# A change to a kernel

A Trainium2 kernel in raw Bass. Each change is traced through the code before it is run; then its result is given, and at the end why.

## The inputs

The reference program's inputs, by name, type and shape:

~~~text
x: float32 [8, 64, 512]
ctx_1024: float32 [8, 1601, 512]
mask_SxS2_ik0: int32 [64, 1601]
L0_xattn_Wq: float32 [512, 512]
L0_xattn_Wk: float32 [512, 512]
L0_xattn_Wv: float32 [512, 512]
L0_xattn_gru_wih: float32 [1536, 512]
L0_xattn_gru_whh: float32 [1536, 512]
L0_xattn_gru_bih: float32 [1536]
L0_xattn_gru_bhh: float32 [1536]
L0_xattn_slot_norm_w: float32 [512]
L0_xattn_input_norm_w: float32 [512]
L0_attn_ln_w: float32 [512]
L0_attn_ln_b: float32 [512]
L0_attn_A_log: float32 [512, 16]
L0_attn_B_mat: float32 [512, 16]
L0_attn_C_mat: float32 [512, 16]
L0_attn_D_vec: float32 [512]
L0_attn_out_w: float32 [512, 512]
L0_attn_out_b: float32 [512]
L0_attn_ln2_w: float32 [512]
L0_attn_ln2_b: float32 [512]
L0_attn_ffn1_w: float32 [2048, 512]
L0_attn_ffn1_b: float32 [2048]
L0_attn_ffn2_w: float32 [512, 2048]
L0_attn_ffn2_b: float32 [512]
L0_ffn_conv_w: float32 [512, 512, 3]
L0_ffn_conv_b: float32 [512]
L0_ffn_wqkv: float32 [1536, 512]
L0_ffn_bqkv: float32 [1536]
L0_ffn_wo: float32 [512, 512]
L0_ffn_bo: float32 [512]
L0_ffn_ln1_g: float32 [512]
L0_ffn_ln1_b: float32 [512]
L0_ffn_gate_w: float32 [512, 8]
L0_ffn_gate_b: float32 [8]
L0_ffn_w1: float32 [8, 512, 2048]
L0_ffn_b1: float32 [8, 2048]
L0_ffn_w2: float32 [8, 2048, 512]
L0_ffn_b2: float32 [8, 512]
L0_ffn_ln2_g: float32 [512]
L0_ffn_ln2_b: float32 [512]
L1_xattn_Wq: float32 [512, 512]
L1_xattn_bq: float32 [512]
L1_xattn_Wk: float32 [512, 512]
L1_xattn_bk: float32 [512]
L1_xattn_Wv: float32 [512, 512]
L1_xattn_bv: float32 [512]
L1_xattn_Wo: float32 [512, 512]
L1_xattn_bo: float32 [512]
L1_attn_Wq: float32 [512, 512]
L1_attn_bq: float32 [512]
L1_attn_Wk: float32 [512, 512]
L1_attn_bk: float32 [512]
L1_attn_Wv: float32 [512, 512]
L1_attn_bv: float32 [512]
L1_attn_Wo: float32 [512, 512]
L1_attn_bo: float32 [512]
L1_ffn_router_w: float32 [512, 8]
L1_ffn_w1: float32 [8, 512, 2048]
L1_ffn_w2: float32 [8, 2048, 512]
~~~

## The kernel

This version passes the check below. Parts that the changes do not touch are left out, as marked.

~~~python
import numpy as np
import concourse.bass as bass
from concourse import mybir
from contextlib import ExitStack, contextmanager
FP32, BF16, I32 = mybir.dt.float32, mybir.dt.bfloat16, mybir.dt.int32
FP32R = mybir.dt.float32r
ALU, ACT, AX = mybir.AluOpType, mybir.ActivationFunctionType, mybir.AxisListType
B, S, D = 8, 64, 512
T = B * S
P = 128
KC = D // P
M = 1601
MT = -(-M // P)
# ... lines 14 to 18 left out
E_, F = 8, 2048
# ... lines 20 to 22 left out
RING = 4
# ... lines 24 to 36 left out
VAT, _n = {}, 0
for _k, _w in VECS:
    VAT[_k] = _n
    _n += _w
NVEC = _n
# ... lines 42 to 47 left out
SQ = ["ident", "ones_d", "ones", "blockmask", "causal", "earlier", "rot"]
class Marks:
    def __init__(self):
        self.at, self.per = {}, {}
class Steps:
# ... lines 53 to 55 left out
    def load(self, key, name=None, by=16):
        self.count[key] = self.count.get(key, 0) + by
        if name:
            self.new.at[name] = (key, self.count[key], self.inside)
        return self.sems[key], by
    def step(self, name=None, by=1):
        return self.load(self.own_key, name, by)
    def same(self, name, other=None):
        self.new.at[name] = self.new.at[other] if other else (self.own_key, self.count[self.own_key], self.inside)
    def done(self, name, back=0):
        key, n, loop = self.marks.at.get(name, (self.own_key, 1, None))
        per, reps = self.marks.per.get((loop, key), (0, 1))
        if loop is None:
            return self.sems[key], n
        if loop == self.inside:
            assert n - per * back >= 0, (name, n, per)
            return self.sems[key], n - per * back + self.i * per
        return self.sems[key], n + per * (reps - 1)
    def last(self, *names, back=0):
        last = {}
        for name in names:
            key, n, _ = self.marks.at.get(name, (self.own_key, 1, None))
            if n >= last.get(key, (0, None))[0]:
                last[key] = n, name
        return [self.done(name, back) for _, name in last.values()]
    def ahead(self, name, key, loop):
        self.new.at[name] = (key, self.count[key], loop)
    def own(self):
        n = self.count.get(self.own_key, 0)
        if self.inside is not None:
            n = n + self.i * self.marks.per.get((self.inside, self.own_key), (0, 1))[0]
        return self.sems[self.own_key], n
    @contextmanager
    def loop(self, eng, name, reps):
        before = dict(self.count)
        with eng.Fori(0, reps) as i:
            self.i, self.inside = i, name
            yield i
        self.i, self.inside = None, None
        for key, n in list(self.count.items()):
            per = n - before.get(key, 0)
            if per:
# ... lines 98 to 104 stand in the diff
def build(nc, marks, new, t, stages=(1, 2, 3, 4, 5, 6)):
    ctx = ExitStack()
    with ctx:
        address = {}
# ... lines 109 to 113 left out
        X = sb("X", [P, KC, T])
        TS = [sb(f"T{k}", [P, KC, T]) for k in range(6)]
        ring = [sb(f"ring{s}", [P, KC, D]) for s in range(RING)]
        RA, RB, RC = (sb(n, [P, MT * D]) for n in ("RA", "RB", "RC"))
# ... lines 118 to 126 left out
        C = {n: sq[:, k, :] for k, n in enumerate(SQ)}
        vec = sb("vec", [P, NVEC])
        rows = sb("rows", [P, NROW])
        gw = sb("gw", [P, 2, KC, E_])
# ... lines 131 to 134 left out
        rstd = sb("rstd", [P, T])
# ... lines 136 to 142 left out
        ring_part = [part(f"W_part{s}", f"ring{s}") for s in range(RING)]
        WH = [part("W_high0", "RB", 2), part("W_high1", "RC", 2), part("W_high2", "RA", 2)]
        XH, XL = part("X_high", "T4"), part("X_low", "T5")
# ... lines 146 to 149 left out
        assert address["T5"] == address["T4"] + 4 * KC * T and address["T1"] == address["T0"] + 4 * KC * T
        GH = [part("G_high0", "RA", 0), part("G_high1", "RA", 1)]
        SLH, SLL = part("state_high", "RA", 2), part("state_low", "T1")
        SNH, SNL = part("update_high", "T5"), part("update_low", "PTs")
# ... lines 154 to 159 stand in the diff
        def v(name, c=0):
            k = VAT[name] + c
            return vec[:, k:k + 1]
        def row(name, n):
# ... lines 164 to 166 left out
        def bank(k, n=512):
            return PS[:, k, 0:n]
        EXPERT = ["a0", "a1", "b0", "a2", "b1", "a3", "b2", "b3"]
# ... lines 170 to 183 left out
        if 6 in stages:
            order += [("s6.moe", None)]
        slot, before, place = {}, {}, 0
        last = [None] * RING
# ... lines 188 to 197 stand in the diff
                last[place % RING] = name
                place += 1
        before_wk_high = before.get("s4.wo")
        if 4 in stages:
# ... lines 202 to 204 left out
        def wt(name):
            return ring[slot[name]]
# ... lines 207 to 216 left out
        bank_reader = {}
        def linear_pe(pe, at, tag, terms, banks, outs, after=(), chunks=None):
# ... lines 219 to 236 left out
        def linear_out(act, at, tag, banks, outs, op):
            for n, oc in enumerate(outs):
                act.wait_ge(*at.done(f"{tag}.{oc}"))
                op(bank(banks[n % len(banks)]), oc).then_inc(*at.step(f"{tag}.{oc}.out"))
# ... lines 241 to 247 stand in the diff
            for c in range(KC):
                pe.wait_ge(*at.done(f"{tag}.square.{c}"))
                mm = pe.matmul(bank(6), C["ones_d"], squared[:, c, :], start=(c == 0), stop=(c == KC - 1))
            mm.then_inc(*at.step(f"{tag}.var"))
            bank_reader[6] = f"{tag}.root"
        def token_sums(pe, at, done, x, ready, cols):
            for c in range(KC):
                if c < len(ready):
                    pe.wait_ge(*at.done(ready[c]))
# ... lines 257 to 264 left out
        def spread_pe(pe, at, done, ready, x, k0):
            pe.wait_ge(*at.done(ready))
            for u in range(NTG):
                r = slice(u * HD, (u + 1) * HD)
                mm = pe.matmul(PS[:, k0 + u, 3 * P:4 * P], C["ident"][r, u * HD:u * HD + 1].broadcast_to([HD, P]), x[r, :], start=True, stop=True)
            mm.then_inc(*at.step(done))
        def norm_mean(pe, at, tag, x, after, k0=0):
            if bank_reader.get(6):
                pe.wait_ge(*at.done(bank_reader[6]))
            token_sums(pe, at, f"{tag}.mean", x, after, slice(0, P))
            for k in range(k0, k0 + NTG):
                if k != 6 and bank_reader.get(k):
                    pe.wait_ge(*at.done(bank_reader[k]))
            spread_pe(pe, at, f"{tag}.mean.all", f"{tag}.mean.out", MEAN, k0)
        def norm_squares(pe, at, tag, squared):
# ... lines 280 to 287 stand in the diff
            norm_squares(pe, at, tag, TS[5])
            norm_scale(pe, at, tag)
        def norm_root(act, at, tag, eps):
            act.wait_ge(*at.done(f"{tag}.var"))
            act.activation(RSTD, PS[:, 6, P:2 * P], ACT.Sqrt, bias=v(eps)).then_inc(*at.step(f"{tag}.root"))
        def norm_act(act, at, tag, eps, xc):
            act.activation(unread[:, :], C["ident"][:, 0:1], ACT.Sqrt).then_inc(*at.step())
            for c in range(KC):
# ... lines 296 to 309 stand in the diff
                    op = dve.scalar_tensor_tensor(out=by_group(y[:, c, :]), in0=by_group(xc[:, c, :]), scalar=v(w, c), in1=spread(k0),
                                                    op0=ALU.mult, op1=ALU.mult)
                else:
                    op = dve.tensor_tensor(by_group(y[:, c, :]), by_group(xc[:, c, :]), spread(k0), ALU.mult)
                op.then_inc(*at.step(f"{tag}.done.{c}"))
                if b:
# ... lines 316 to 321 stand in the diff
            pe.matmul(ps, a, xl, start=False, stop=False)
            return pe.matmul(ps, b, xh, start=False, stop=stop)
        SL, SN, UP, RG, ZG = TS[0], TS[1], TS[2], TS[3], TS[4]
# ... lines 325 to 334 left out
        GRU = [("whh0", "r", 0, True, False), ("whh2", "gh", 4, True, True), ("wih0", "r", 0, False, True),
# ... lines 336 to 407 left out
        def s1_pe(pe, at):
# ... lines 409 to 444 left out
            for it in range(3):
# ... lines 446 to 514 left out
                def recurrent(k):
                    w, tag, banks, first, last = GRU[k]
                    xh, xl, ready = (SLH, SLL, "state") if w[:3] == "whh" else (SNH, SNL, "update")
# ... lines 518 to 561 left out
        def s1_act(act, at):
# ... lines 563 to 565 left out
            def merged_out(j, kcs):
                g = GATES[j]
                for kc in kcs:
# ... lines 569 to 571 left out
                    act.activation(SPARE[j][kc], bank(MBANK[j][kc]).rearrange("p (c k) -> p c k", c=KC), ACT.Copy,
                                   scale=v("in_w", kc)).then_inc(*at.step(f"s1.m{g}.{kc}.out"))
# ... lines 574 to 585 left out
            def root(b):
# ... lines 587 to 598 left out
            for it in range(3):
# ... lines 600 to 632 left out
                def high(k):
                    w = f"{L}.{GRU[k][0]}"
                    act.wait_ge(*at.done(w))
                    if k >= 2:
                        act.wait_ge(*at.done(f"{L}.{GRU[k - 2][0]}.used"))
                    act.activation(GH[k % 2][:, :, :], wt(w)[:, :, :], ACT.Copy).then_inc(*at.step(w + ".high"))
# ... lines 639 to 714 left out
        def s1_dve(dve, at):
# ... lines 716 to 741 left out
            for it in range(3):
# ... lines 743 to 792 left out
                def low(k):
# ... lines 794 to 839 left out
                for c in range(KC):
                    dve.wait_ge(*at.own())
                    dve.wait_ge(*at.done(f"{L}.gx.{c}"))
                    dve.tensor_tensor(UP[:, c, :], UP[:, c, :], bank(c), ALU.add).then_inc(*at.step(f"{L}.pre.{c}"))
                    at.same(f"{L}.gx.{c}.out", f"{L}.pre.{c}")
                low(5)
                for c in range(KC):
                    dve.wait_ge(*at.done(f"{L}.n.{c}"))
                    dve.tensor_tensor(RG[:, c, :], SL[:, c, :], UP[:, c, :], ALU.subtract).then_inc(*at.step())
                for c in range(KC):
                    dve.wait_ge(*at.done(f"{L}.z.{c}.out"))
                    dve.wait_ge(*at.own())
                    dve.tensor_tensor(RG[:, c, :], RG[:, c, :], ZG[:, c, :], ALU.mult).then_inc(*at.step())
                dve.wait_ge(*at.done(f"{L}.z.3"))
                dve.wait_ge(*at.own())
                for c in range(KC):
                    dve.tensor_tensor(SL[:, c, :], UP[:, c, :], RG[:, c, :], ALU.add).then_inc(*at.step(f"{L}.sl.{c}"))
                at.same(f"{L}.sl")
            dve.wait_ge(*at.own())
            for c in range(KC):
                dve.tensor_tensor(X[:, c, :], X[:, c, :], SL[:, c, :], ALU.add).then_inc(*at.step(f"x1.{c}"))
# ... lines 861 to 874 stand in the diff
                at.same(w(k) + ".used", f"{tag}.h{s}.3")
# ... lines 876 to 883 stand in the diff
                        mm = triple(pe, bank(4 + oc), high_at(k), w(k), c, oc, HH[s % 2][:, c, :], HL[s % 2][:, c, :],
# ... lines 885 to 890 stand in the diff
                    at.same(f"{tag}.Y{s}", f"{tag}.y3")
# ... lines 892 to 952 stand in the diff
        def FFN(k):
            return f"s2.ffn{1 if EXPERT[k][0] == 'a' else 2}_{EXPERT[k][1]}"
        def s2_pool(pool, at):
            pool.wait_ge(*at.done("s2.decay"))
            pool.tensor_tensor(pw[:, 0], abc[:, 1], abc[:, 2], ALU.mult).then_inc(*at.step())
# ... lines 958 to 967 stand in the diff
                    pe.wait_ge(*at.done(bank_reader[c]))
                y = bank(c).rearrange("p (b s) -> p b s", b=B)
                for j in range(S):
# ... lines 971 to 974 left out
                        mm.then_inc(*at.step(f"s2.lags.{c}.{j // LAGS}"))
                bank_reader[c] = "s2.silu"
            linear_pe(pe, at, "s2.out", [("s2.out", Y2)], (0, 1, 2, 3), range(KC), ["s2.silu"])
# ... lines 978 to 991 stand in the diff
                n = pe_from[c] * S
                act.activation(Y2[:, c, n:T], bank(c)[:, n:T], ACT.Silu).then_inc(*at.step())
# ... lines 994 to 1009 stand in the diff
                for c, b0, b1 in dve_shares:
# ... lines 1011 to 1027 stand in the diff
                dve.scalar_tensor_tensor(out=X[:, c, :], in0=bank(4 + c), scalar=v("ffn2_b", c), in1=X[:, c, :],
                                             op0=ALU.add, op1=ALU.add).then_inc(*at.step(f"s2.ffn.y{c}.out"))
            at.same("x2", "s2.ffn.y3.out")
        KBD = [RB4[0], RB4[1]]
        PT = RC4[1]
        probs = [x.rearrange("p c (h k) -> p (c h) k", k=P) for x in (RC4[0], RA4[0])]
# ... lines 1034 to 1038 left out
        def attn_pool(pool, at, tag, K, ready):
# ... lines 1040 to 1042 left out
            for due in at.last(*ready):
                pool.wait_ge(*due)
# ... lines 1045 to 1146 left out
        def values_pe(pe, at, tag, w, x, banks):
            for tt in range(T // P):
# ... lines 1149 to 1155 left out
                mm.then_inc(*at.step(f"{tag}.{tt}"))
                bank_reader[k] = f"{tag}.{tt}.out"
            at.same(w + ".used", f"{tag}.3")
        def values_dve(dve, at, tag, V, bias, banks):
            for tt in range(T // P):
                dve.wait_ge(*at.done(f"{tag}.{tt}"))
# ... lines 1162 to 1191 stand in the diff
                dve.tensor_tensor(ga, ps, row("gate_b", E_).unsqueeze(1).broadcast_to([P, 4, E_]), ALU.add).then_inc(*at.step(f"{tag}.logits.out"))
            else:
                dve.tensor_copy(ga, ps).then_inc(*at.step(f"{tag}.logits.out"))
            dve.wait_ge(*at.own())
            dve.tensor_reduce(gst[:, 0:4], ga, AX.X, ALU.max).then_inc(*at.step())
            dve.wait_ge(*at.own())
            dve.tensor_tensor(ga, ga, bc(gst[:, 0:4]), ALU.subtract).then_inc(*at.step(f"{tag}.sub"))
            dve.wait_ge(*at.done(f"{tag}.exp"))
            dve.tensor_reduce(gst[:, 4:8], ga, AX.X, ALU.add).then_inc(*at.step())
            dve.wait_ge(*at.own())
            dve.reciprocal(gst[:, 4:8], gst[:, 4:8]).then_inc(*at.step())
            dve.wait_ge(*at.own())
            dve.tensor_tensor(ga, ga, bc(gst[:, 4:8]), ALU.mult).then_inc(*at.step(f"{tag}.probs"))
        def s3_pool(pool, at):
            if 2 in stages:
                pool.wait_ge(*at.done("x2"))
# ... lines 1208 to 1215 stand in the diff
                pe.wait_ge(*due)
            for oc in range(KC):
                if bank_reader.get(oc):
# ... lines 1219 to 1230 left out
            linear_pe(pe, at, "s3.q", [("s3.wq", X3)], (4, 5, 6, 7), range(KC), cv)
            linear_pe(pe, at, "s3.k", [("s3.wk", X3)], (0, 1, 2, 3), range(KC))
            values_pe(pe, at, "s3.v", "s3.wv", X3, (4, 5, 6, 7))
# ... lines 1234 to 1257 stand in the diff
            linear_out(act, at, "s3.cv", (0, 1, 2, 3), range(KC), lambda ps, c: act.activation(X3[:, c, :], ps, ACT.Identity, bias=v("conv_b", c)))
# ... lines 1259 to 1274 stand in the diff
            dve.wait_ge(*at.own())
            dve.tensor_copy(XPAD[:, :, :, 1:S + 1].rearrange("p c b s -> p (c b) s"),
# ... lines 1277 to 1304 stand in the diff
            dve.wait_ge(*at.own())
            norm_dve(dve, at, "s3.ln2", X3, acc, w="ln2_g", b="ln2b3", xc=X3)
            dve.wait_ge(*at.own())
            for c in range(KC):
                dve.tensor_tensor(X[:, c, :], X[:, c, :], acc[:, c, :], ALU.add).then_inc(*at.step(f"x3.{c}"))
# ... lines 1310 to 1326 left out
        SCALE = HD ** -0.5
# ... lines 1328 to 1479 left out
        def s4_act(act, at):
# ... lines 1481 to 1506 left out
            def turn_out(b, s):
                to, of = turn_wait(act, at, b, s)
# ... lines 1509 to 1520 left out
        def s4_dve(dve, at):
# ... lines 1522 to 1534 left out
            def maxima(b, g, h, q):
# ... lines 1536 to 1540 left out
                dve.tensor_tensor_reduce(out=prob[2 * a + q][:, cols].rearrange("p (j m) -> p j m", m=MB),
                                         in0=PS[:, 2 * q:2 * q + 2, 0:MB], in1=maskneg[:, cols].rearrange("p (j m) -> p j m", m=MB),
                                         scale=-SCALE, scalar=least4[a][q][:, 0:1] if h else 3e38, op0=ALU.add, op1=ALU.min,
# ... lines 1544 to 1559 left out
            def turn_out(b, s):
                to, of = turn_wait(dve, at, b, s)
# ... lines 1562 to 1802 left out
        def _(sync):
            at = Steps(sems, "out_stored", marks, new)
            for dst, src in ((X[:, :, :], t["x"]), (sq[:, :, :], t["squares"]), (vec[:, :], t["vecs"])):
                sync.dma_start(dst, src).then_inc(*at.load("x_loaded", "x"))
            for name, tile in order:
                if tile == "made":
                    for dst, src in ((rows[:, :], t["rows"]), (gw[:, :, :, :], t["gates"]), (misc[:, 256:448].rearrange("p (a b) -> p a b", a=3), t["abc"])):
                        sync.dma_start(dst, src).then_inc(*at.load("consts_loaded", "consts"))
                    at.same("abc", "consts")
                    continue
                if tile is not None:
                    if before[name]:
                        sync.wait_ge(*at.done(before[name] + ".used"))
                    if before[name] == "s1.0.G":
                        sync.wait_ge(*at.done("s1.G.stored"))
                    source = t["tiles"][tile] if isinstance(tile, int) else scratch[("s1.G", "s1.m0", "s1.m1", "s1.m2").index(tile)]
                    if not isinstance(tile, int):
                        sync.wait_ge(*at.done(f"{tile}.stored"))
# ... lines 1821 to 1834 stand in the diff
                        sync.dma_start(wt6(n), t["experts6"][0, n]).then_inc(*at.load(home6[n][1]))
                        at.ahead(f"s6.w{n}", home6[n][1], "s6.loop")
                    with at.loop(sync, "s6.loop", E_ // 2 - 1) as i:
                        for n in range(AHEAD6, 2 * AHEAD6):
                            sync.wait_ge(*at.done(f"s6.w{n - AHEAD6}.used"))
                            sync.dma_start(wt6(n), t["experts6"][i, n]).then_inc(*at.load(home6[n % AHEAD6][1], f"s6.w{n}"))
                        for n in range(AHEAD6):
                            sync.wait_ge(*at.done(f"s6.w{n + AHEAD6}.used"))
                            sync.dma_start(wt6(n), t["experts6"][i + 1, n]).then_inc(*at.load(home6[n][1]))
                    for n in range(AHEAD6, 2 * AHEAD6):
                        sync.wait_ge(*at.done(f"s6.w{n - AHEAD6}.used"))
                        sync.dma_start(wt6(n), t["experts6"][E_ // 2 - 1, n]).then_inc(*at.load(home6[n % AHEAD6][1]))
            sync.wait_ge(*at.done(f"x{max(stages)}"))
            sync.dma_start(t["out"], X[:, :, :]).then_inc(*at.load("out_stored", "stored"))
            sync.wait_ge(sems["out_stored"], 16)
        @block.gpsimd
        def _(pool):
            at = Steps(sems, "pool_done", marks, new)
# ... lines 1853 to 1878 left out
            at = Steps(sems, "vector_done", marks, new)
            dve.wait_ge(*at.done("x"))
            dve.tensor_copy(idb[:, :], C["ident"]).then_inc(*at.step("idb", AHEAD))
# ... lines 1882 to 1887 left out
def layout(i):
# ... lines 1889 to 1904 left out
    src = dict(slot_w=g + "slot_norm_w", in_w=g + "input_norm_w", bih=g + "gru_bih", bhh=g + "gru_bhh", ln_w=a0 + "ln_w",
               ln_b=a0 + "ln_b", D=a0 + "D_vec", out_b=a0 + "out_b", ln2_w=a0 + "ln2_w", ln2_b=a0 + "ln2_b",
               ffn1_b=a0 + "ffn1_b", ffn2_b=a0 + "ffn2_b", conv_b=f0 + "conv_b", bqkv=f0 + "bqkv", bo3=f0 + "bo",
               ln1_g=f0 + "ln1_g", ln1_b=f0 + "ln1_b", ln2_g=f0 + "ln2_g", ln2b3=f0 + "ln2_b", b1=f0 + "b1", b2=f0 + "b2",
# ... lines 1909 to 1915 left out
    gates = np.stack([f(f0 + "gate_w").reshape(KC, P, E_), f("L1_ffn_router_w").reshape(KC, P, E_)]).transpose(2, 0, 1, 3)
# ... lines 1917 to 1953 left out
~~~

## The check

Each version is built for the chip and then run in the instruction-level simulator with its race detector on. The run must end, and the outputs must be finite and agree with the reference within bounds. A version can fail by a data race, a semaphore race, a deadlock, NaN or inf, wrong values, a read of memory that it has not written, or a refusal by the build. The simulator fills memory that was never written with NaN and refuses most reads of bytes that still belong to an earlier tile.

## Change 1, to the kernel above

~~~diff
--- before.py
+++ after.py
@@ -98,7 +98,7 @@
                 self.new.per[name, key] = (per, reps)
                 self.count[key] = n + per * (reps - 1)
 def sem_names():
-    return (["tensor_done", "scalar_done", "vector_done", "pool_done", "x_loaded", "consts_loaded", "G_stored", "merged_stored0", "merged_stored1", "merged_stored2", "mask_loaded", "out_stored"]
+    return (["tensor_done", "scalar_done", "vector_done", "pool_done", "x_loaded", "consts_loaded", "G_stored", "merged_stored0", "merged_stored1", "merged_stored2", "mask_loaded", "out_stored", "gates_stored", "gates_spread"]
             + [f"weights_loaded{s}" for s in range(RING)]
             + [f"spare_loaded{s}" for s in range(4)]
             + [f"ctxT_loaded{u}{h}" for u in (0, 1) for h in (0, 1)] + [f"ctxN_loaded{u}{h}" for u in (0, 1) for h in (0, 1)])
@@ -154,6 +154,7 @@
         SQ1 = nc.alloc_sbuf_tensor_at("squares1", [P, KC, T], FP32, offset=address["PTs"])
         unused3 = nc.alloc_sbuf_tensor_at("unused", [P, 3, D], BF16, offset=address["maskneg"])
         unused = [unused3[:, k, :] for k in range(3)]
+        gates_out = nc.dram_tensor("gates_of_tokens", (E_, T), FP32).ap()
         scratch = [nc.dram_tensor(f"merged{k}", (P, KC, D), FP32).ap() for k in range(4)]
         QB = PR[:, 1, 0:KC * P].rearrange("p (c k) -> p c k", c=KC)
         PS = ctx.enter_context(nc.psum_tensor("PS", [P, 8, 512], FP32))
@@ -188,10 +189,11 @@
         for name, tile in order:
             if tile is None:
                 place = -(-place // RING) * RING
-                before[name] = [x for x in last if x]
-                for k, x in enumerate(EXPERT if name == "s3.moe" else ()):
-                    slot[f"{name}.{x}"] = k % RING
-                    last[k % RING] = f"{name}.{x}"
+                for k in range(len(EXPERT) * E_ if name == "s3.moe" else 0):
+                    tag = f"{name}{k // 8}.{EXPERT[k % 8]}"
+                    slot[tag] = k % RING
+                    before[tag] = last[k % RING]
+                    last[k % RING] = tag
             else:
                 slot[name] = place % RING
                 before[name] = last[place % RING]
@@ -241,7 +243,7 @@
         def chunk_steps(name, suffix=""):
             return [f"{name}{c}{suffix}" for c in range(KC)]
         NTG = T // P
-        MEAN, RSTD = rstd[:, 0:P], rstd[:, P:2 * P]
+        MEAN, RSTD, RSTD2 = (rstd[:, k * P:(k + 1) * P] for k in range(3))
         def norm_var(pe, at, tag, squared):
             if bank_reader.get(6):
                 pe.wait_ge(*at.done(bank_reader[6]))
@@ -280,8 +282,7 @@
             token_sums(pe, at, f"{tag}.var", squared, [f"{tag}.square.{c}" for c in range(KC)], slice(P, 2 * P))
             bank_reader[6] = f"{tag}.root"
         def norm_scale(pe, at, tag, k0=0):
-            pe.wait_ge(*at.done(f"{tag}.centred.{KC - 1}"))
-            spread_pe(pe, at, f"{tag}.scale", f"{tag}.inverse", RSTD, k0)
+            spread_pe(pe, at, f"{tag}.scale", f"{tag}.inverse", RSTD2 if tag == "s2.ln1" else RSTD, k0)
             bank_reader.update({k0 + u: f"{tag}.done" for u in range(NTG)})
         def norm_pe(pe, at, tag, x, after):
             norm_mean(pe, at, tag, x, after)
@@ -296,14 +297,16 @@
                 act.wait_ge(*at.done(f"{tag}.centred.{c}"))
                 act.activation(TS[5][:, c, :], xc[:, c, :], ACT.Square).then_inc(*at.step(f"{tag}.square.{c}"))
             norm_root(act, at, tag, eps)
-        def norm_dve(dve, at, tag, x, y, w=None, b=None, xc=None, k0=0):
+        def norm_centre(dve, at, tag, x, xc, k0=0):
             dve.wait_ge(*at.done(f"{tag}.mean"))
             dve.tensor_copy(MEAN, PS[:, 6, 0:P]).then_inc(*at.step(f"{tag}.mean.out"))
             dve.wait_ge(*at.done(f"{tag}.mean.all"))
             for c in range(KC):
                 dve.tensor_tensor(by_group(xc[:, c, :]), by_group(x[:, c, :]), spread(k0), ALU.subtract).then_inc(*at.step(f"{tag}.centred.{c}"))
+        def norm_inverse(dve, at, tag):
             dve.wait_ge(*at.done(f"{tag}.root"))
             dve.reciprocal(RSTD, RSTD).then_inc(*at.step(f"{tag}.inverse"))
+        def norm_apply(dve, at, tag, xc, y, w=None, b=None, k0=0):
             dve.wait_ge(*at.done(f"{tag}.scale"))
             for c in range(KC):
                 if w:
@@ -316,6 +319,10 @@
                     dve.wait_ge(*at.own())
                     dve.tensor_scalar(y[:, c, :], y[:, c, :], v(b, c), None, ALU.add).then_inc(*at.step(f"{tag}.done.{c}"))
             at.same(f"{tag}.done")
+        def norm_dve(dve, at, tag, x, y, w=None, b=None, xc=None, k0=0):
+            norm_centre(dve, at, tag, x, xc, k0)
+            norm_inverse(dve, at, tag)
+            norm_apply(dve, at, tag, xc, y, w, b, k0)
         def triple(pe, ps, high, w, c, oc, xh, xl, start, stop):
             a, b = high[:, c, oc * P:(oc + 1) * P], ring_part[slot[w]][:, c, oc * P:(oc + 1) * P]
             pe.matmul(ps, a, xh, start=start, stop=False)
@@ -861,14 +868,14 @@
             at.same("x1")
         def high_at(k):
             return WH[2] if k == 0 else WH[k % 2]
-        def expert_pe(pe, at, tag, w, inloop):
+        def expert_pe(pe, at, tag, w, ahead=None, between=None):
             def hidden(s, k):
                 pe.wait_ge(*at.done(w(k) + ".low"))
                 for oc in range(KC):
                     if s:
                         pe.wait_ge(*at.done(f"{tag}.h{s - 1}.{oc}.out"))
-                    elif inloop:
-                        pe.wait_ge(*at.done(f"{tag}.h3.{oc}.out", back=1))
+                    elif ahead:
+                        pe.wait_ge(*at.done(f"{ahead}.h3.{oc}.out"))
                     for c in range(KC):
                         mm = triple(pe, bank(oc), high_at(k), w(k), c, oc, XH[:, c, :], XL[:, c, :], c == 0, c == KC - 1)
                     mm.then_inc(*at.step(f"{tag}.h{s}.{oc}"))
@@ -876,8 +883,8 @@
             def output(s, k):
                 pe.wait_ge(*at.done(w(k) + ".low"))
                 for oc in range(KC):
-                    if s == 0 and inloop:
-                        pe.wait_ge(*at.done(f"{tag}.y{oc}.out", back=1))
+                    if s == 0 and bank_reader.get(4 + oc):
+                        pe.wait_ge(*at.done(bank_reader[4 + oc]))
                     for c in range(KC):
                         if oc == 0:
                             pe.wait_ge(*at.done(f"{tag}.h{s}.{c}.low"))
@@ -885,6 +892,7 @@
                                     s == 0 and c == 0, s == FS - 1 and c == KC - 1)
                     if s == FS - 1:
                         mm.then_inc(*at.step(f"{tag}.y{oc}"))
+                        bank_reader[4 + oc] = f"{tag}.y{oc}.out"
                 if s < FS - 1:
                     mm.then_inc(*at.step(f"{tag}.Y{s}"))
                 else:
@@ -892,61 +900,66 @@
                 at.same(w(k) + ".used", f"{tag}.Y{s}")
             for k, x in enumerate(EXPERT):
                 (hidden if x[0] == "a" else output)(int(x[1]), k)
-        def first_high_act(act, at, w):
-            act.wait_ge(*at.done(w(0)))
-            act.activation(high_at(0)[:, :, :], wt(w(0))[:, :, :], ACT.Copy).then_inc(*at.step(w(0) + ".high"))
-        def expert_act(act, at, tag, w, func, bias, raw, inloop):
-            def high(k):
-                act.wait_ge(*at.done(w(k)))
-                if k >= 3:
-                    act.wait_ge(*at.done(w(k - 2) + ".used"))
-                elif inloop:
-                    act.wait_ge(*at.done(w((0, 7, 6)[k]) + ".used", back=1))
-                act.activation(high_at(k)[:, :, :], wt(w(k))[:, :, :], ACT.Copy).then_inc(*at.step(w(k) + ".high"))
-            if inloop:
-                high(0)
+                if between and k in between:
+                    between[k]()
+            bank_reader.update({k: f"{tag}.h3.{k}.out" for k in range(4)})
+        def expert_high(act, at, w, k, ahead=None):
+            act.wait_ge(*at.done(w(k)))
+            if k >= 3:
+                act.wait_ge(*at.done(w(k - 2) + ".used"))
+            elif ahead:
+                act.wait_ge(*at.done(ahead((0, 7, 6)[k]) + ".used"))
+            act.activation(high_at(k)[:, :, :], wt(w(k))[:, :, :], ACT.Copy).then_inc(*at.step(w(k) + ".high"))
+        def expert_low(eng, at, w, k):
+            eng.wait_ge(*at.done(w(k) + ".high"))
+            eng.tensor_tensor(ring_part[slot[w(k)]][:, :, :], wt(w(k))[:, :, :], high_at(k)[:, :, :].bitcast(FP32),
+                              ALU.subtract).then_inc(*at.step(w(k) + ".low"))
+        def expert_act(act, at, tag, w, func, bias, raw, made, ahead=None, w_ahead=None, between=None):
             for k, x in enumerate(EXPERT):
-                if k + 1 < len(EXPERT):
-                    high(k + 1)
+                for n in range(k, k + 2):
+                    if n == made and n < len(EXPERT):
+                        expert_high(act, at, w, n, w_ahead)
+                        made += 1
                 if x[0] != "a":
+                    if between and k in between:
+                        between[k]()
                     continue
                 s = int(x[1])
                 if s >= 2:
                     act.wait_ge(*at.done(f"{tag}.Y{s - 2}"))
-                elif inloop:
-                    act.wait_ge(*at.done(f"{tag}.Y{s + 2}", back=1))
+                elif ahead:
+                    act.wait_ge(*at.done(f"{ahead}.Y{s + 2}"))
                 for oc in range(KC):
                     act.wait_ge(*at.done(f"{tag}.h{s}.{oc}"))
                     if s:
                         act.wait_ge(*at.done(f"{tag}.h{s - 1}.{oc}.low"))
-                    elif inloop:
-                        act.wait_ge(*at.done(f"{tag}.h3.{oc}.low", back=1))
+                    elif ahead:
+                        act.wait_ge(*at.done(f"{ahead}.h3.{oc}.low"))
                     act.activation(raw[:, oc, :], bank(oc), func, bias=bias(4 * s + oc)).then_inc(*at.step())
                     act.activation(HH[s % 2][:, oc, :], bank(oc), func, bias=bias(4 * s + oc)).then_inc(*at.step(f"{tag}.h{s}.{oc}.out"))
-        def first_low_pool(pool, at, w):
-            pool.wait_ge(*at.done(w(0) + ".high"))
-            pool.tensor_tensor(ring_part[slot[w(0)]][:, :, :], wt(w(0))[:, :, :], high_at(0)[:, :, :].bitcast(FP32),
-                               ALU.subtract).then_inc(*at.step(w(0) + ".low"))
-        def expert_dve(dve, at, tag, w, raw):
+                if between and k in between:
+                    between[k]()
+        def expert_dve(dve, at, tag, w, raw, made, between=None):
             for k, x in enumerate(EXPERT):
-                if k + 1 < len(EXPERT):
-                    dve.wait_ge(*at.done(w(k + 1) + ".high"))
-                    dve.tensor_tensor(ring_part[slot[w(k + 1)]][:, :, :], wt(w(k + 1))[:, :, :], high_at(k + 1)[:, :, :].bitcast(FP32),
-                                      ALU.subtract).then_inc(*at.step(w(k + 1) + ".low"))
+                if k + 1 < len(EXPERT) and k + 1 >= made:
+                    expert_low(dve, at, w, k + 1)
                 if x[0] == "a":
                     s = int(x[1])
                     for oc in range(KC):
                         dve.wait_ge(*at.done(f"{tag}.h{s}.{oc}.out"))
                         dve.tensor_tensor(HL[s % 2][:, oc, :], raw[:, oc, :], HH[s % 2][:, oc, :].bitcast(FP32),
                                           ALU.subtract).then_inc(*at.step(f"{tag}.h{s}.{oc}.low"))
-        def split_act(act, at, tag, x, ready):
+                if between and k in between:
+                    between[k]()
+        def split_act(act, at, tag, x, ready, b):
             for c in range(KC):
                 act.wait_ge(*at.done(f"{ready}.{c}"))
-                act.activation(XH[:, c, :], x[:, c, :], ACT.Copy).then_inc(*at.step(f"{tag}.high{c}"))
-        def split_dve(dve, at, tag, x):
+                act.activation(XH[:, c, :], x[:, c, :], ACT.Identity, bias=v(b, c)).then_inc(*at.step(f"{tag}.high{c}"))
+        def split_dve(dve, at, tag, x, b):
             for c in range(KC):
                 dve.wait_ge(*at.done(f"{tag}.high{c}"))
-                dve.tensor_tensor(XL[:, c, :], x[:, c, :], XH[:, c, :].bitcast(FP32), ALU.subtract).then_inc(*at.step(f"{tag}.split"))
+                dve.scalar_tensor_tensor(out=XL[:, c, :], in0=x[:, c, :], scalar=v(b, c), in1=XH[:, c, :].bitcast(FP32),
+                                         op0=ALU.add, op1=ALU.subtract).then_inc(*at.step(f"{tag}.split"))
         abc = misc[:, 256:448].rearrange("p (a c n) -> p a c n", a=3, c=KC)
         R2, N2, Y2 = TS[0], TS[1], TS[2]
         xn, y = (a[:, :, :].rearrange("p c (b s) -> p c b s", b=B) for a in (N2, Y2))
@@ -958,10 +971,16 @@
             for j in range(1, S):
                 pool.wait_ge(*at.own())
                 pool.tensor_tensor(pw[:, j], pw[:, j - 1], abc[:, 0], ALU.mult).then_inc(*at.step("s2.powers"))
-            first_low_pool(pool, at, FFN)
+            expert_low(pool, at, FFN, 0)
         def s2_pe(pe, at):
-            norm_pe(pe, at, "s2.ln", X, chunk_steps("x1.") if 1 in stages else ["x"])
-            norm_pe(pe, at, "s2.ln1", R2, chunk_steps("s2.ln.done."))
+            norm_mean(pe, at, "s2.ln", X, chunk_steps("x1.") if 1 in stages else ["x"])
+            norm_squares(pe, at, "s2.ln", TS[5])
+            for k in range(4, 8):
+                if k != 6 and bank_reader.get(k):
+                    pe.wait_ge(*at.done(bank_reader[k]))
+            norm_scale(pe, at, "s2.ln1")
+            spread_pe(pe, at, "s2.ln.scale", "s2.ln.inverse", RSTD, 4)
+            bank_reader.update({k: "s2.ln.done" for k in range(4, 8)})
             pe.wait_ge(*at.done("s2.ln1.done"))
             for c in CONV_PE:
                 if bank_reader.get(c):
@@ -978,14 +997,13 @@
             norm_pe(pe, at, "s2.ln2", R2, chunk_steps("s2.out.", ".out"))
             for due in at.last("s2.split", *(f"s2.out.{c}.out" for c in range(KC))):
                 pe.wait_ge(*due)
-            expert_pe(pe, at, "s2.ffn", FFN, False)
-            bank_reader.update({k: f"s2.ffn.h3.{k}.out" for k in range(4)})
-            bank_reader.update({4 + k: f"s2.ffn.y{k}.out" for k in range(4)})
+            expert_pe(pe, at, "s2.ffn", FFN)
         def s2_act(act, at):
             if 1 not in stages:
                 diagonals_act(act, at, range(DIAGS))
-            norm_act(act, at, "s2.ln", "eps5", N2)
-            norm_act(act, at, "s2.ln1", "eps5", N2)
+            norm_act(act, at, "s2.ln", "eps5", R2)
+            act.wait_ge(*at.done("s2.ln1.var"))
+            act.activation(RSTD2, RSTD2, ACT.Sqrt, bias=v("eps5")).then_inc(*at.step("s2.ln1.root"))
             diagonals_act(act, at, range(DIAGS, len(lag_groups)))
             for c in CONV_PE:
                 act.wait_ge(*at.done(f"s2.lags.{c}.{S // LAGS - 1}"))
@@ -994,16 +1012,24 @@
             act.wait_ge(*at.done("s2.conv"))
             for c, b0, b1 in dve_shares:
                 act.activation(Y2[:, c, b0 * S:b1 * S], Y2[:, c, b0 * S:b1 * S], ACT.Silu).then_inc(*at.step("s2.silu"))
-            first_high_act(act, at, FFN)
+            expert_high(act, at, FFN, 0)
             norm_act(act, at, "s2.ln2", "eps5", N2)
-            split_act(act, at, "s2", N2, "s2.ln2.done")
-            expert_act(act, at, "s2.ffn", FFN, ACT.Gelu, lambda k: v("ffn1_b", k), TS[3], False)
+            split_act(act, at, "s2", N2, "s2.ln2.done", "ln2_b")
+            expert_act(act, at, "s2.ffn", FFN, ACT.Gelu, lambda k: v("ffn1_b", k), TS[3], 1)
         def s2_dve(dve, at):
             if 1 not in stages:
                 response_dve(dve, at)
-            norm_dve(dve, at, "s2.ln", X, R2, xc=N2)
-            dve.wait_ge(*at.own())
-            norm_dve(dve, at, "s2.ln1", R2, N2, w="ln_w", b="ln_b", xc=N2)
+            norm_centre(dve, at, "s2.ln", X, R2)
+            norm_inverse(dve, at, "s2.ln")
+            dve.wait_ge(*at.own())
+            dve.tensor_tensor(RSTD2, RSTD, RSTD, ALU.mult).then_inc(*at.step())
+            dve.wait_ge(*at.own())
+            dve.tensor_tensor(RSTD2, RSTD2, PS[:, 6, P:2 * P], ALU.mult).then_inc(*at.step("s2.ln1.var"))
+            dve.wait_ge(*at.done("s2.ln1.root"))
+            dve.reciprocal(RSTD2, RSTD2).then_inc(*at.step())
+            dve.wait_ge(*at.own())
+            dve.tensor_tensor(RSTD2, RSTD2, RSTD, ALU.mult).then_inc(*at.step("s2.ln1.inverse"))
+            norm_apply(dve, at, "s2.ln1", R2, N2, "ln_w", "ln_b")
             for c, b0, b1 in dve_shares:
                 dve.tensor_scalar(Y2[:, c, b0 * S:b1 * S], N2[:, c, b0 * S:b1 * S], kconv[:, c, 0:1], None, ALU.mult).then_inc(*at.step("s2.conv"))
             for j in range(1, S):
@@ -1011,17 +1037,19 @@
                     dve.wait_ge(sems["vector_done"], at.count["vector_done"] - len(dve_shares) + 1)
                     dve.scalar_tensor_tensor(out=y[:, c, b0:b1, j:S], in0=xn[:, c, b0:b1, 0:S - j], scalar=kconv[:, c, j:j + 1],
                                                  in1=y[:, c, b0:b1, j:S], op0=ALU.mult, op1=ALU.add).then_inc(*at.step("s2.conv"))
+            norm_apply(dve, at, "s2.ln", R2, R2, k0=4)
             for c in range(KC):
                 dve.wait_ge(*at.done(f"s2.out.{c}"))
+                dve.wait_ge(*at.own())
                 dve.scalar_tensor_tensor(out=R2[:, c, :], in0=bank(c), scalar=v("out_b", c), in1=R2[:, c, :],
                                              op0=ALU.add, op1=ALU.add).then_inc(*at.step(f"s2.out.{c}.out"))
             at.same("s2.res", "s2.out.3.out")
             dve.wait_ge(*at.own())
-            norm_dve(dve, at, "s2.ln2", R2, N2, w="ln2_w", b="ln2_b", xc=N2)
-            split_dve(dve, at, "s2", N2)
+            norm_dve(dve, at, "s2.ln2", R2, N2, w="ln2_w", xc=N2)
+            split_dve(dve, at, "s2", N2, "ln2_b")
             for c in range(KC):
                 dve.tensor_tensor(X[:, c, :], X[:, c, :], R2[:, c, :], ALU.add).then_inc(*at.step())
-            expert_dve(dve, at, "s2.ffn", FFN, TS[3])
+            expert_dve(dve, at, "s2.ffn", FFN, TS[3], 1)
             for c in range(KC):
                 dve.wait_ge(*at.done(f"s2.ffn.y{c}"))
                 dve.wait_ge(*at.own())
@@ -1162,30 +1190,30 @@
                 dve.tensor_tensor(V[:, tt, :], bank(banks[tt % len(banks)]), row(bias, D), ALU.add).then_inc(*at.step(f"{tag}.{tt}.out"))
         XPAD = RC[:, 4200:4200 + KC * B * (S + 2)].rearrange("p (c b s) -> p c b s", c=KC, b=B)
         X3, Q3, K3, V3, O3 = TS[1], TS[2], TS[3], TS[4], TS[0]
-        def MOE(k):
-            return f"s3.moe.{EXPERT[k]}"
+        def MOE(i):
+            return lambda k: f"s3.moe{i}.{EXPERT[k]}"
         PB = RA[:, 0:E_ * T].rearrange("p (e t) -> p e t", e=E_)
         gl = misc[:, 64:96].rearrange("p (a e) -> p a e", e=E_)
         gm, gs = misc[:, 96:100], misc[:, 100:104]
         gT = misc[0:E_, 0:0 + 512]
-        ga = RC[:, 0:32].rearrange("p (a e) -> p a e", e=E_)
-        gst = RC[:, 64:128]
-        def gate_pe(pe, at, tag, x, w, after):
+        ga = rstd[:, 3 * P:3 * P + 32].rearrange("p (a e) -> p a e", e=E_)
+        gst = rstd[:, 3 * P + 32:3 * P + 96]
+        def gate_pe(pe, at, tag, x, w, after, k=0):
             for due in at.last(*after):
                 pe.wait_ge(*due)
-            if bank_reader.get(0):
-                pe.wait_ge(*at.done(bank_reader[0]))
+            if bank_reader.get(k):
+                pe.wait_ge(*at.done(bank_reader[k]))
             for tt in range(T // P):
                 for c in range(KC):
-                    mm = pe.matmul(PS[:, 0, tt * E_:(tt + 1) * E_], x[:, c, tt * P:(tt + 1) * P], gw[:, w, c, :],
+                    mm = pe.matmul(PS[:, k, tt * E_:(tt + 1) * E_], x[:, c, tt * P:(tt + 1) * P], gw[:, w, c, :],
                                       start=(c == 0), stop=(c == KC - 1))
             mm.then_inc(*at.step(f"{tag}.logits"))
-            bank_reader[0] = f"{tag}.logits.out"
+            bank_reader[k] = f"{tag}.logits.out"
         def gate_act(act, at, tag):
             act.wait_ge(*at.done(f"{tag}.sub"))
             act.activation(ga, ga, ACT.Exp).then_inc(*at.step(f"{tag}.exp"))
-        def gate_dve(dve, at, tag, bias):
-            ps = PS[:, 0, 0:32].rearrange("p (a e) -> p a e", e=E_)
+        def gate_dve(dve, at, tag, bias, k=0):
+            ps = PS[:, k, 0:32].rearrange("p (a e) -> p a e", e=E_)
             bc = lambda a: a.unsqueeze(2).broadcast_to([P, 4, E_])
             dve.wait_ge(*at.done(f"{tag}.logits"))
             if bias:
@@ -1208,8 +1236,13 @@
             pool.memset(XPAD[:, :, :, 0:1], 0.0).then_inc(*at.step())
             pool.memset(XPAD[:, :, :, S + 1:S + 2], 0.0).then_inc(*at.step("s3.pad"))
             attn_pool(pool, at, "s3.at", K3, [f"s3.k.{c}.out" for c in range(KC)])
-            with at.loop(pool, "s3.loop", E_) as i:
-                first_low_pool(pool, at, MOE)
+            expert_low(pool, at, MOE(0), 0)
+            pool.wait_ge(*at.done("s3.gT.out"))
+            pool.dma_start(gates_out, gT).then_inc(*at.load("gates_stored", "s3.gates"))
+            pool.wait_ge(*at.done("s3.gates"))
+            pool.dma_start(PB, gates_out.unsqueeze(0).broadcast_to([P, E_, T])).then_inc(*at.load("gates_spread", "s3.pb"))
+            for i in range(1, E_):
+                expert_low(pool, at, MOE(i), 0)
         def s3_pe(pe, at):
             norm_pe(pe, at, "s3.ln", X, chunk_steps("s2.ffn.y", ".out") if 2 in stages else ["x"])
             for due in at.last("s3.padded", "s3.pad"):
@@ -1234,24 +1267,16 @@
             attn_pe(pe, at, "s3.at", Q3, V3, [f"s3.q.{c}.out" for c in range(KC)] + [f"s3.v.{c}.out" for c in range(4)])
             linear_pe(pe, at, "s3.o", [("s3.wo", O3)], (0, 1, 2, 3), range(KC), ["s3.at.O3.out"])
             norm_pe(pe, at, "s3.ln1", X3, [f"s3.o.{c}.out" for c in range(KC)])
-            gate_pe(pe, at, "s3.g", X3, 0, ["s3.ln1.done"])
-            pe.wait_ge(*at.done("s3.g.probs"))
-            for tt in range(4):
-                mm = pe.transpose(PS[0:E_, 1, tt * P:(tt + 1) * P], ga[:, tt, :], C["ident"])
-            mm.then_inc(*at.step("s3.gT"))
-            pe.wait_ge(*at.done("s3.gT.out"))
-            for x in range(E_):
-                k = 2 + x % 2
-                if x >= 2:
-                    pe.wait_ge(*at.done(f"s3.pb.{x - 2}.out"))
-                mm = pe.matmul(bank(k), C["ident"][0:E_, x:x + 1].broadcast_to([E_, P]), gT, start=True, stop=True)
-                mm.then_inc(*at.step(f"s3.pb.{x}"))
-            for due in at.last("s3.pb.6.out", "s3.pb.7.out", "s3.split"):
-                pe.wait_ge(*due)
-            with at.loop(pe, "s3.loop", E_) as i:
-                expert_pe(pe, at, "s3.moe", MOE, True)
-            bank_reader.update({k: f"s3.moe.h3.{k}.out" for k in range(4)})
-            bank_reader.update({4 + k: f"s3.moe.y{k}.out" for k in range(4)})
+            def gates_turned():
+                pe.wait_ge(*at.done("s3.g.probs"))
+                for tt in range(4):
+                    mm = pe.transpose(PS[0:E_, 5, tt * P:(tt + 1) * P], ga[:, tt, :], C["ident"])
+                mm.then_inc(*at.step("s3.gT"))
+                bank_reader[5] = "s3.gT.out"
+            pe.wait_ge(*at.done("s3.split"))
+            for i in range(E_):
+                expert_pe(pe, at, f"s3.moe{i}", MOE(i), f"s3.moe{i - 1}" if i else None,
+                          {0: lambda: gate_pe(pe, at, "s3.g", X3, 0, ["s3.x4.3"], 4), 1: gates_turned} if i == 0 else None)
             norm_pe(pe, at, "s3.ln2", X3, chunk_steps("s3.x5."))
         def s3_act(act, at):
             norm_act(act, at, "s3.ln", "eps5", TS[0])
@@ -1259,16 +1284,17 @@
             linear_out(act, at, "s3.q", (4, 5, 6, 7), range(KC), lambda ps, c: act.activation(Q3[:, c, :], ps, ACT.Identity, bias=v("bqkv", c)))
             linear_out(act, at, "s3.k", (0, 1, 2, 3), range(KC), lambda ps, c: act.activation(K3[:, c, :], ps, ACT.Identity, bias=v("bqkv", 4 + c)))
             attn_act(act, at, "s3.at")
+            expert_high(act, at, MOE(0), 0)
+            expert_high(act, at, MOE(0), 1)
             norm_act(act, at, "s3.ln1", "eps5", X3)
-            split_act(act, at, "s3", X3, "s3.ln1.done")
-            gate_act(act, at, "s3.g")
-            act.wait_ge(*at.done("s3.gT"))
-            act.activation(gT, PS[0:E_, 1, :], ACT.Copy).then_inc(*at.step("s3.gT.out"))
-            for x in range(E_):
-                act.wait_ge(*at.done(f"s3.pb.{x}"))
-                act.activation(PB[:, x, :], bank(2 + x % 2), ACT.Copy).then_inc(*at.step(f"s3.pb.{x}.out"))
-            with at.loop(act, "s3.loop", E_) as i:
-                expert_act(act, at, "s3.moe", MOE, ACT.Relu, lambda k: vec[:, bass.ds(i * 16 + (VAT["b1"] + k), 1)], TS[0], True)
+            split_act(act, at, "s3", X3, "s3.ln1.done", "ln1_b")
+            def gates_out_act():
+                act.wait_ge(*at.done("s3.gT"))
+                act.activation(gT, PS[0:E_, 5, :], ACT.Copy).then_inc(*at.step("s3.gT.out"))
+            for i in range(E_):
+                expert_act(act, at, f"s3.moe{i}", MOE(i), ACT.Relu, lambda k: v("b1", 16 * i + k), TS[0], 0 if i else 2,
+                           f"s3.moe{i - 1}" if i else None, MOE(i - 1) if i else None,
+                           {0: lambda: gate_act(act, at, "s3.g"), 1: gates_out_act} if i == 0 else None)
             norm_act(act, at, "s3.ln2", "eps5", X3)
         def s3_dve(dve, at):
             norm_dve(dve, at, "s3.ln", X, TS[0], xc=TS[0])
@@ -1277,28 +1303,33 @@
                                 TS[0][:, :, :].rearrange("p c (b s) -> p (c b) s", s=S)).then_inc(*at.step("s3.padded"))
             values_dve(dve, at, "s3.v", V3, "bv3", (4, 5, 6, 7))
             attn_dve(dve, at, "s3.at", K3, [f"s3.k.{c}.out" for c in range(KC)], O3, C["blockmask"])
+            expert_low(dve, at, MOE(0), 1)
             for c in range(KC):
                 dve.wait_ge(*at.done(f"s3.o.{c}"))
                 dve.scalar_tensor_tensor(out=X3[:, c, :], in0=bank(c), scalar=v("bo3", c), in1=X3[:, c, :],
                                              op0=ALU.add, op1=ALU.add).then_inc(*at.step(f"s3.o.{c}.out"))
             dve.wait_ge(*at.own())
-            norm_dve(dve, at, "s3.ln1", X3, X3, w="ln1_g", b="ln1_b", xc=X3)
-            gate_dve(dve, at, "s3.g", True)
-            split_dve(dve, at, "s3", X3)
+            norm_dve(dve, at, "s3.ln1", X3, X3, w="ln1_g", xc=X3)
+            split_dve(dve, at, "s3", X3, "ln1_b")
+            dve.wait_ge(*at.own())
+            for c in range(KC):
+                dve.tensor_scalar(X3[:, c, :], X3[:, c, :], v("ln1_b", c), None, ALU.add).then_inc(*at.step(f"s3.x4.{c}"))
             acc, tmp = TS[2], TS[3]
-            dve.memset(acc[:, :, :], 0.0).then_inc(*at.step("s3.acc0"))
-            dve.wait_ge(*at.done("s3.pb.7.out"))
-            with at.loop(dve, "s3.loop", E_) as i:
-                expert_dve(dve, at, "s3.moe", MOE, TS[0])
+            for i in range(E_):
+                L = f"s3.moe{i}"
+                expert_dve(dve, at, L, MOE(i), TS[0], 0 if i else 2, {0: lambda: gate_dve(dve, at, "s3.g", True, 4)} if i == 0 else None)
+                if i == 0:
+                    dve.wait_ge(*at.done("s3.pb"))
                 for c in range(KC):
-                    dve.wait_ge(*at.done(f"s3.moe.y{c}"))
+                    dve.wait_ge(*at.done(f"{L}.y{c}"))
+                    to = tmp if i else acc
                     dve.wait_ge(*at.own())
-                    dve.scalar_tensor_tensor(out=tmp[:, c, :], in0=bank(4 + c), scalar=vec[:, bass.ds(i * 4 + (VAT["b2"] + c), 1)],
-                                                 in1=PB[:, i, :], op0=ALU.add, op1=ALU.mult).then_inc(*at.step(f"s3.moe.y{c}.out"))
-                    dve.wait_ge(*at.own())
-                    dve.tensor_tensor(acc[:, c, :], acc[:, c, :], tmp[:, c, :], ALU.add).then_inc(*at.step())
-            dve.wait_ge(*at.own())
-            dve.wait_ge(*at.done("s3.moe.y3"))
+                    dve.scalar_tensor_tensor(out=to[:, c, :], in0=bank(4 + c), scalar=v("b2", 4 * i + c), in1=PB[:, i, :],
+                                             op0=ALU.add, op1=ALU.mult).then_inc(*at.step(f"{L}.y{c}.out"))
+                    if i:
+                        dve.wait_ge(*at.own())
+                        dve.tensor_tensor(acc[:, c, :], acc[:, c, :], tmp[:, c, :], ALU.add).then_inc(*at.step())
+            dve.wait_ge(*at.own())
             for c in range(KC):
                 dve.tensor_tensor(X3[:, c, :], X3[:, c, :], acc[:, c, :], ALU.add).then_inc(*at.step(f"s3.x5.{c}"))
             at.same("s3.x5")
@@ -1821,14 +1852,12 @@
                     sync.dma_start(ring[slot[name]][:, :, :], source).then_inc(*at.load(f"weights_loaded{slot[name]}", name))
                     continue
                 if name == "s3.moe":
-                    for x in before[name]:
-                        sync.wait_ge(*at.done(x + ".used"))
-                if name == "s3.moe":
-                    with at.loop(sync, "s3.loop", E_) as i:
+                    for i in range(E_):
                         for k, x in enumerate(EXPERT):
-                            prev = EXPERT[(k - RING) % 8]
-                            sync.wait_ge(*at.done(f"{name}.{prev}.used", back=0 if k >= RING else 1))
-                            sync.dma_start(ring[k % RING][:, :, :], t["experts3"][i, k]).then_inc(*at.load(f"weights_loaded{k % RING}", f"{name}.{x}"))
+                            tag = f"{name}{i}.{x}"
+                            if before[tag]:
+                                sync.wait_ge(*at.done(before[tag] + ".used"))
+                            sync.dma_start(ring[k % RING][:, :, :], t["experts3"][i, k]).then_inc(*at.load(f"weights_loaded{k % RING}", tag))
                 else:
                     for n in range(AHEAD6):
                         sync.wait_ge(*at.done(home6[n][2]))
~~~

### Trace

1. The hunks in order.
- `sem_names`: two new semaphores, `gates_stored` and `gates_spread`.
- DRAM: `gates_out`, (8, 512) FP32.
- Slot planner: `s3.moe` becomes 64 tags `s3.moe{i}.{x}`, slot `k % 4`; `before["s6.moe"]` goes.
- `rstd`: `RSTD2` in columns 256:384; `ga`, `gst` move from RC to `rstd` 384:480.
- `norm_scale` loses its `centred.3` wait; `norm_dve` is cut into centre, inverse and apply.
- `expert_pe/act/dve`, `expert_high`, `expert_low`: `inloop` becomes `ahead`, plus `made` and `between`.
- `split_*`: the bias is added during the split.
- s2: one statistics pass serves two norms; banks 0-3 and 4-7 hold the spreads.
- s3: the expert loop is unrolled, the gate moves into expert 0 (banks 4, 5), and `PB` is filled by DMA from Pool.
- Sync: the loop is unrolled.

2. Semaphores and DRAM. The printed list gives 14+4+4+4+4 = 30 names, against 256 in hardware. Pool does `dma_start(gates_out, gT)` with +16 on `gates_stored`, waits 16 through `s3.gates`, then issues the broadcast load. The Trainium skill's DMA page says a dependent DMA must wait for the full completion count of the first, and this wait is that. Source `[P, E_, T]` and destination `PB` are both [128, 8, 512]. Closed.

3. Planner and sync. `place` is rounded up to a multiple of 4. Tags 0 to 3 take the last four ring users as `before`. Tag 4 (`s3.moe0.b1`, slot 0) gets `s3.moe0.a0`; tag 8 (`s3.moe1.a0`) gets the tag on slot 0 before it, k=4, `s3.moe0.b1`; tag 63 is `s3.moe7.b3` in slot 3. Sync uses `ring[k % RING]` with k in 0..7, which agrees since 8 % 4 = 0. `.used` is published by `at.same(w(k) + ".used", ...)` with the same string, so later tiles find `s3.moe7.*.used`. Each reload follows the PE use, which follows low, high and the preceding load, so no two loads share a pending count. The printed sync branch for s6 waits on `home6[n][2]` and never reads `before["s6.moe"]`. Closed.

4. Dropped `centred.3` wait: can the spread overwrite banks 0-3 while DVE still reads the mean there? `spread_pe` waits on `{tag}.inverse`; that waits on root, root on var, var on every square, and each square on `centred.c`. The order is transitive. For `s2.ln1` the inverse comes later still on DVE. Closed.

5. s2 statistics. DVE waits own, forms `RSTD*RSTD`, waits own, multiplies by `PS[:, 6, P:2P]` (one PSUM input, legal), and ACT takes the root under `s2.ln1.var`. DVE reciprocates after `s2.ln1.root`, waits own, and multiplies by `RSTD`. With r² · var as the second variance and zero second mean, the factor r·r2 applied to the centred `R2` is right.
Does `s2.ln.scale`, which writes bank 6 (k0=4, u=2), meet that DVE read? PE first issues `norm_scale("s2.ln1")`, waiting on `s2.ln1.inverse`, which is after the read. Banks 4, 5 and 7 have the `bank_reader` waits just before. Closed.

6. The held spread. `bank_reader` 4..7 becomes `s2.ln.done`. Conv writes the `CONV_PE` banks after `s2.ln1.done`; DVE later applies `norm_apply(..., R2, R2, k0=4)`. `s2.ln2` waits on `bank_reader[6]` before bank 6. The residual add has a new `at.own()` before reading `R2`. In-place `R2` has no other reader on another engine: ACT's squares ended before root, and the PE mean of ln1 is gone. `RSTD` is rewritten by `s2.ln2.root` after PE has issued later sums that depend on `s2.out`, so the spread has read it. Closed.

7. Split with bias. ln2 without `b` publishes `done.c` at the multiply. ACT makes `XH` as x+b; DVE makes `XL` as (x+b)−XH. In s3, `X3` is then given its bias in place: split_dve has waited on every `s3.high{c}`, so ACT has read all of `X3`, and an own wait precedes. `gate_pe` waits on `s3.x4.3`. Closed.

8. Early `expert_high(MOE(0), 0)` and `1`. Index 0 writes `WH[2]`, RA floats 4096..6143; index 1 writes `WH[1]`, RC 4096..6143. `XPAD` is RC 4200..6311, an overlap. Does PE still read it? ACT has passed `linear_out(... "s3.cv")`, which waits on all four conv outputs, so those reads are over and so are the pad writes they waited on. The loads need the preceding ring users, at latest `s3.wo`; `s3.o` on PE has four banks and needs no `s3.o.c.out`, so DVE's wait in `expert_low(MOE(0), 1)` cannot close a cycle there. Where `RA4` and `RC4` are cut is left out, so the verdict cannot rest on that.

9. `made` counts. Expert 0: ACT made=2; k=0 makes nothing, k=1 makes 2, k=6 makes 7. DVE lows start at 2; Pool did 0 and DVE did 1. Experts 1..7: made=0, so k=0 makes 0 and 1; Pool lows 0, DVE 1..7. s2: made=1, Pool low 0. Each piece is made once. Across experts `(0, 7, 6)[k]` names the last users of `WH[2]`, `WH[1]`, `WH[0]`. `HH` waits on `Y2`, `Y3` of the previous expert; `raw` waits on `h3.low`; banks 0-3 wait on `h3.out`; banks 4-7 wait on `y.out` through `bank_reader`. Closed.

10. Gate inside expert 0, as a cycle test. PE: hidden 0, logits to bank 4, hidden 1, wait probs, transpose into bank 5, then b0. ACT: h0, exp after `sub`, high 2, h1, gT copy. DVE: h0 lows, gate (waits logits, exp), low 2, h1 lows. Exp waits only on DVE `sub`; probs waits on exp; gT waits on probs; `high(2)` has no PE wait. No cycle. `output(0)` waits on `s3.g.logits.out` for bank 4 and `s3.gT.out` for bank 5, set earlier in build order. Bank 5 gets the transpose with no reader wait of its own, but it follows `s3.g.probs`, which descends from the finished attention and `s3.o`. Closed.

11. `PB`. RA floats 0..4095, adjacent to `WH[2]` at 4096, not overlapping. The load follows `s3.gT.out`, after attention has consumed RA. DVE waits `s3.pb` before its first read. Pool's wait on the gates holds up `expert_low(MOE(1), 0)`, which gT does not need.

12. Accumulation. i=0 writes `acc` directly, so no memset is needed; i≥1 writes `tmp`, waits own, then adds. The own wait before each `tmp` write orders successive trips. The `b1` and `b2` columns, 16·i+k and 4·i+c, match the old dynamic ones. The final `x5` add has an own wait, and `s3.ln2` finds `bank_reader` of expert 7.

13. Forecast. The riskiest new access is the early `WH[1]` write over `XPAD`, closed by `act.wait_ge(*at.done(f"{tag}.{oc}"))` in `linear_out` for `s3.cv`. Second is the bank 6 spread beside the variance read, closed by PE's earlier wait on `s2.ln1.inverse`. No fault follows from the printed lines; a remaining use of an old name or of `rstd` 256:480 in omitted lines is the residual risk. A pass is expected.

Verdict before the run: it passes the check (chance of passing: 85 in 100).

### Result

The version passed the check. It also gave the right result on a Trainium2 chip.

## Why change 1 passed

A near version deadlocked:

~~~text
DeadlockException: Deadlock detected!
simulate(): machine quiescent with 62 timeline(s) still parked — deadlock:
  core 0 I-187: parked on SemWait { wait: SyncWait { sync_type: semaphore, id: 100, ant_name: Some("tensor_done"), wait_mode: sem_ge_imm, wait_value: Some(402), wait_reg: None }, receive_overhead_ns: 0 }
  core 0 I-19078: parked on SemWait { wait: SyncWait { sync_type: semaphore, id: 101, ant_name: Some("scalar_done"), wait_mode: sem_ge_imm, wait_value: Some(650), wait_reg: None }, receive_overhead_ns: 7 }
[cut]
~~~

From that version to this one (the hunks that bear on the fault; 3 others are left out):

~~~diff
--- before.py
+++ after.py
@@ -915,5 +915,5 @@
             eng.tensor_tensor(ring_part[slot[w(k)]][:, :, :], wt(w(k))[:, :, :], high_at(k)[:, :, :].bitcast(FP32),
                               ALU.subtract).then_inc(*at.step(w(k) + ".low"))
-        def expert_act(act, at, tag, w, func, bias, raw, made, ahead=None, w_ahead=None):
+        def expert_act(act, at, tag, w, func, bias, raw, made, ahead=None, w_ahead=None, between=None):
             for k, x in enumerate(EXPERT):
                 for n in range(k, k + 2):
@@ -936,5 +938,7 @@
                     act.activation(raw[:, oc, :], bank(oc), func, bias=bias(4 * s + oc)).then_inc(*at.step())
                     act.activation(HH[s % 2][:, oc, :], bank(oc), func, bias=bias(4 * s + oc)).then_inc(*at.step(f"{tag}.h{s}.{oc}.out"))
-        def expert_dve(dve, at, tag, w, raw, made):
+                if between and k in between:
+                    between[k]()
+        def expert_dve(dve, at, tag, w, raw, made, between=None):
             for k, x in enumerate(EXPERT):
                 if k + 1 < len(EXPERT) and k + 1 >= made:
@@ -1283,10 +1289,11 @@
             norm_act(act, at, "s3.ln1", "eps5", X3)
             split_act(act, at, "s3", X3, "s3.ln1.done", "ln1_b")
-            gate_act(act, at, "s3.g")
-            act.wait_ge(*at.done("s3.gT"))
-            act.activation(gT, PS[0:E_, 5, :], ACT.Copy).then_inc(*at.step("s3.gT.out"))
+            def gates_out_act():
+                act.wait_ge(*at.done("s3.gT"))
+                act.activation(gT, PS[0:E_, 5, :], ACT.Copy).then_inc(*at.step("s3.gT.out"))
             for i in range(E_):
                 expert_act(act, at, f"s3.moe{i}", MOE(i), ACT.Relu, lambda k: v("b1", 16 * i + k), TS[0], 0 if i else 2,
-                           f"s3.moe{i - 1}" if i else None, MOE(i - 1) if i else None)
+                           f"s3.moe{i - 1}" if i else None, MOE(i - 1) if i else None,
+                           {0: lambda: gate_act(act, at, "s3.g"), 1: gates_out_act} if i == 0 else None)
             norm_act(act, at, "s3.ln2", "eps5", X3)
         def s3_dve(dve, at):
~~~

The easiest place to break is expert 0, where PE now issues the gate between expert pieces. EXPERT starts a0, a1, so PE runs hidden 0, the logits, hidden 1, then `gates_turned`. Hidden 1 waits `pe.wait_ge(*at.done(f"{tag}.h{s - 1}.{oc}.out"))`, the copies ACT makes of hidden 0.

The near version had this ACT order before `expert_act`: `gate_act`, `act.wait_ge(*at.done("s3.gT"))`, gT copy. ACT waited for a transpose that PE issues only after hidden 1, and hidden 1 waited for ACT's h0 copies, queued behind that wait: a cycle. The parked wait on `scalar_done` 650 is likely one for ACT's h0 copies; the message does not name the marks.

The passing version hands ACT `{0: lambda: gate_act(act, at, "s3.g"), 1: gates_out_act}`, called after each piece's copies. ACT has then issued h0 and h1 before waiting for gT. h1's wait on `h0.low` is met because DVE makes those lows before `gate_dve`; `expert_high` of piece 2 waits directly only on its weights. The deciding rule comes from the code: each engine reaches a wait only after its earlier instructions. The DVE move also differs; the cycle needs only ACT's order. DVE's move alone was not run.

The trace in hindsight. The forecast was right. Step 10 decided it: it set out all three engine orders inside expert 0 and found no cycle, with ACT's gT copy after h1. The overlap recounts: 4200 + 4·8·66 = 6312, so `XPAD` ends at 6311. Step 13 ranks the early `WH[1]` write as riskiest, while the near run shows the gate order was the fragile place. Steps 8 and 11 rest on the left-out `part` helper for their offsets, and step 8 says the `RA4` and `RC4` cuts are not printed. The pass settles, for this run, step 13's doubt over old names and `rstd` 256:480.

To carry over. When work that crosses engines is moved between the pieces of one engine's loop, check that every other engine's queue places its share after the results the first engine needs before reaching it.
